# A change to a kernel

A Trainium2 kernel in raw Bass. Each change is traced through the code before it is run; then its result is given, and at the end why.

## The inputs

From the reference program:

~~~python
kernel_name = 'mk_xattn_seq_d2_seqx_r4_e37ab4'
~~~

The reference program's inputs, by name, type and shape:

~~~text
x: float32 [32, 128, 512]
ctx_2048: float32 [32, 128, 512]
mask_Bx1xSxS2_ff0: float32 [32, 1, 128, 128]
L0_xattn_w_qk: float32 [128, 128]
L0_xattn_w_v: float32 [128, 128]
L0_xattn_b_v: float32 [128]
L0_xattn_w_t: float32 [128, 128]
L0_xattn_b_t: float32 [128]
L1_xattn_Wq: float32 [512, 512]
L1_xattn_bq: float32 [512]
L1_xattn_Wk: float32 [512, 128]
L1_xattn_bk: float32 [128]
L1_xattn_Wv: float32 [512, 128]
L1_xattn_bv: float32 [128]
L1_xattn_Wo: float32 [512, 512]
L1_xattn_bo: float32 [512]
L1_xattn_gamma: float32 [512]
L1_xattn_beta: float32 [512]
~~~

## The kernel

This version passes the check below. Parts that the changes do not touch are left out, as marked.

~~~python
from contextlib import ExitStack
import numpy as np
import concourse.bass as bass
from concourse import mybir
F32 = mybir.dt.float32
F32R = mybir.dt.float32r
I32 = mybir.dt.int32
ALU = mybir.AluOpType
ACT = mybir.ActivationFunctionType
AX = mybir.AxisListType
P = 128
B = 32
PAIRS = B // 2
N = 512
KC = N // P
KV = 8
G = 4
HD = 16
SCALE = 0.25
COL_EPS = 1e-7
LN_EPS = 1e-6
# ... lines 22 to 25 left out
BW = P + 2
# ... lines 27 to 46 left out
WIDE_USES = (
# ... lines 48 to 50 left out
    ("tva12", 1), ("tva13", 1), ("mx20", 2), ("mx21", 2), ("mx22", 2), ("mx23", 2), ("mx30", 2), ("mx31", 2),
    ("mx32", 2), ("mx33", 2), ("wo1", 3), ("et0", 1), ("et1", 1), ("en11", 1), ("en12", 1), ("z0", 0),
    ("en13", 1), ("m", 2), ("b00", 1), ("b01", 1), ("st00", 2), ("st01", 2), ("st02", 2), ("st03", 2),
    ("st04", 2), ("k", 1), ("st05", 2), ("st06", 2), ("st07", 2), ("z1", 0), ("r0", 2), ("o00", 2), ("o01", 2),
    ("st10", 2), ("st11", 2), ("st12", 2), ("st13", 2), ("v", 1), ("st14", 2), ("st15", 2), ("b10", 1),
    ("b11", 1), ("st16", 2), ("r1", 2), ("st17", 2), ("o10", 2), ("o11", 2), ("vt", 1),
)
# ... lines 58 to 69 stand in the diff
    at, held = past
    held = {bank: (name, back + 1) for bank, (name, back) in held.items()}
    plan = {}
    for name, stage in uses:
        if stage in stages:
            bank = first + at
            plan[name] = (bank, *held.get(bank, (None, 0)))
            held[bank] = (name, 0)
            at = (at + 1) % slots
    return plan, (at, held)
def build_xattn(nc, x, ctx, mask, w_qk, w_v, w_t, b_t, Wq, Wk, Wv, Wo, bo, gamma, beta, columns, consts, out):
    es = ExitStack()
    with es:
        def sb(name, shape, dt=F32):
            return es.enter_context(nc.sbuf_tensor(name, shape, dt))
        def ps(name, shape):
            return es.enter_context(nc.psum_tensor(name, shape, F32))
# ... lines 87 to 103 left out
        att = sb("att", [P, 2, KC, N])
        setup = att[:].rearrange("p a b n -> p (a b n)")
# ... lines 106 to 113 left out
        wo_h = sb("wo_h", [P, G, N], F32R)
        wo_l = sb("wo_l", [P, G, N], F32R)
        bq_s = sb("bq_s", [P, G])
        bo_b = sb("bo_b", [P, N])
        gamma_b = sb("gamma_b", [P, N])
        beta_b = sb("beta_b", [P, N])
# ... lines 120 to 155 left out
        prob = sb("prob", [P, KV, G * P])
        sides = sb("sides", [P, 2, G * P])
        dens = sb("dens", [P, G * P])
        stage_o = prob[:, 0:G]
        stage_kv = x2[:].rearrange("p a j l -> p (a j l)").rearrange("p (w k c) -> p w k c", w=2, k=KC)
        all_masks = prob[:].rearrange("p k n -> p (k n)")
        res, outb = late[:, 0], late[:, 1]
# ... lines 163 to 168 stand in the diff
        yi = sb("yi", [P, 2], I32)
        banks = ps("banks", [P, GEN_SLOTS + WIDE_SLOTS, N])
        SEMS = dict(
            cw_copied=1, xh_done=2, x_split=2, yh_done=2, y_split=2, kb_done=1, kp_done=1, ta_done=4, tv_done=2, xrb_done=2, gam_done=2, out_ready=2, ln_var=6, ln_step=13,
            z_ps=2, tva_ps=8, et_ps=2, k_ps=1, v_ps=1, vt_ps=1, en_ps=8, b_ps=4,
            q_ps=4, r_ps=2, mx_ps=16, m_ps=1, st_ps=16, o_ps=4, wo_ps=2,
# ... lines 175 to 178 left out
            at_done=2, atl_done=2, res_done=2, bns_done=2, ln_sums=1, ln_guess=1,
        )
        sem = {k: es.enter_context(nc.semaphore(k)) for k in SEMS}
# ... lines 182 to 184 left out
        qstack_in = [es.enter_context(nc.semaphore(f"qstack_in{p}")) for p in range(KV // 2)]
        maxrow_in = es.enter_context(nc.semaphore("maxrow_in"))
        qstack_zeros = es.enter_context(nc.semaphore("qstack_zeros"))
        dens_in = es.enter_context(nc.semaphore("dens_in"))
        values_in = es.enter_context(nc.semaphore("values_in"))
        kstack_in = es.enter_context(nc.semaphore("kstack_in"))
        out_sem = [es.enter_context(nc.semaphore(f"out_done{j}")) for j in range(2)]
# ... lines 192 to 214 left out
        wo_high = es.enter_context(nc.semaphore("wo_high"))
        wo_ready = es.enter_context(nc.semaphore("wo_ready"))
# ... lines 217 to 225 stand in the diff
                return
            eng.wait_ge(sem[name], value)
        RELEASE = {}
        for j in range(2):
            RELEASE[f"z{j}"] = ("zl_done", j, 0)
            RELEASE[f"et{j}"] = ("etl_done", j, 1)
            RELEASE[f"r{j}"] = ("xr_done", j, 2)
# ... lines 233 to 255 left out
        def slot(plan, name):
            return plan[name][0]
        def wait_slot(eng, plan, name, i, have=None):
            _, prev, back = plan[name]
            if prev is not None:
                signal, n, stage = RELEASE[prev]
                if have is not None and have[0] == signal:
                    if (1 - back - stage) * SEMS[signal] + n <= have[1] * SEMS[signal] + have[2]:
                        return
                wait(eng, signal, i - back + 1 - stage, n)
# ... lines 266 to 272 left out
        LAST, past = plans((2, 3), past, LAST_GEN_USES, LAST_WIDE_USES)
        END, past = plans((3,), past, LAST_GEN_USES, LAST_WIDE_USES)
        block = es.enter_context(nc.Block())
        @block.sync
        def _(sp):
            def load_x(pair):
                sp.dma_start(xs[:], x[bass.ts(pair, 2)].rearrange("b c n -> c b n")).then_inc(x_in, 16)
            def load_y(pair):
                sp.dma_start(ys[:], ctx[bass.ts(pair, 2)].rearrange("b c n -> c b n")).then_inc(y_in, 16)
# ... lines 282 to 289 stand in the diff
                             outb[:, j:j + 1, :]).then_inc(out_sem[j], 16)
            def stack_q(q):
                if isinstance(q, int) and q == 0:
                    sp.wait_ge(qstack_zeros, 1)
                wait(sp, "qh_done", q, G - 1)
                wait(sp, "st_ps", q - 1, 15)
                for p in range(KV // 2):
# ... lines 297 to 299 left out
                wait(sp, "ql_done", q, G - 1)
# ... lines 301 to 303 left out
            def stack_maxima(q):
                wait(sp, "mrep_done", q, 0)
                sp.dma_start(qstack[96:P:MROW_STEP].rearrange("r p j g l -> r (p j g) l").bitcast(F32),
                             mrep[:].bitcast(F32)).then_inc(maxrow_in, 16)
            def gather_denominators(q, j):
                wait(sp, "side_done", q, 2 * j + 1)
                for odd in range(2):
                    sp.dma_start(dens[odd:P:2], sides[1 - odd:P:2, odd]).then_inc(dens_in, 16)
            def gather_values(q, j):
                sp.wait_ge(dens_in, (2 * q + j + 1) * 32)
                sp.dma_start(sides[1:P:2, 0], sides[1:P:2, 1]).then_inc(values_in, 16)
            def stack_k(i):
# ... lines 316 to 318 left out
                for p in range(KV // 2):
                    rows, heads = slice(32 * p, 32 * p + 32), slice(2 * p, 2 * p + 2)
# ... lines 321 to 369 left out
            def first_iteration(i, load_next, s1, s2, s3, setup=False):
                if s1:
                    next_mask(i)
                if load_next:
                    next_x(i)
                    next_y(i)
                if setup:
                    load_late_weights()
# ... lines 378 to 395 stand in the diff
            sp.dma_start(stage_kv[:, 0], Wk.rearrange("(k p) n -> p k n", p=P)).then_inc(wkv_in, 16)
            sp.dma_start(stage_kv[:, 1], Wv.rearrange("(k p) n -> p k n", p=P)).then_inc(wkv_in, 16)
            sp.dma_start(all_masks, mask.rearrange("b o l s -> (b o l s)").rearrange("(p f) -> p f", p=P)
                         ).then_inc(allmask_in, 16)
            first_iteration(0, True, True, False, False, setup=True)
            iteration(1, True, True, True, False)
            iteration(2, True, True, True, True)
# ... lines 403 to 410 stand in the diff
        def _(pool):
            one_col = one.broadcast_to([P, N])
# ... lines 413 to 417 left out
            def split_x(i, j):
# ... lines 419 to 421 left out
                nc.gpsimd.tensor_tensor(xh[:, j], xs[:, j], one_col, ALU.mult).then_inc(sem["xh_done"], 1)
# ... lines 423 to 444 left out
            def add_bias(i, j, h):
                wait(pool, "ta_raw", i, 4 * j + 2 * h + 1)
                part = ta[:, j, 2 * h:2 * h + 2, 0:X0]
                nc.gpsimd.tensor_tensor(part, part, cb_s[:].unsqueeze(1).broadcast_to([P, 2, X0]), ALU.add
                                        ).then_inc(sem["ta_done"], 1)
            def scale_values(i, j):
                wait(pool, "rowinv_done", i, j)
                wait(pool, "ta_done", i, 2 * j + 1)
                part = ta[:, j, :, 0:BW]
                nc.gpsimd.tensor_tensor(part, part, rowinv[:, j].unsqueeze(2).broadcast_to([P, KC, BW]), ALU.mult
# ... lines 455 to 461 stand in the diff
                wait(pool, "gam_done", q, j)
                nc.gpsimd.tensor_tensor(outb[:, j], outb[:, j], beta_b[:], ALU.add).then_inc(sem["out_ready"], 1)
            def variance(q):
                step = [0]
                def link(ins):
                    ins.then_inc(sem["ln_var"], 1)
                    wait(pool, "ln_var", q, step[0])
                    step[0] += 1
                op = nc.gpsimd.tensor_tensor
                v, t, dev = nv[:, 0], nv[:, 4], nv[:, 5]
                wait(pool, "bns_done", q, 1)
                wait(pool, "nrm_done", q - 1, 1)
# ... lines 474 to 482 left out
            def newton_root(q):
                step = [0]
                def link(ins):
                    ins.then_inc(sem["ln_step"], 1)
                    wait(pool, "ln_step", q, step[0])
                    step[0] += 1
                op = nc.gpsimd.tensor_tensor
                half, t, dev, shift = nv[:, 1], nv[:, 4], nv[:, 5], nv[:, 7]
# ... lines 491 to 496 left out
                op(shift, shift, nv[:, 6], ALU.mult).then_inc(sem["ln_step"], 1)
            def x2_low(i, j):
                wait(pool, "x2h_done", i, j)
                wait(pool, "v_ps", i, 0)
                nc.gpsimd.tensor_tensor(x2l[:, :, j], x2[:, :, j], x2h[:, :, j].bitcast(F32), ALU.subtract).then_inc(sem["x2l_done"], 1)
            def at_low(q, j):
                wait(pool, "ath_done", q, j)
                wait(pool, "wo_ps", q, j - 1)
                nc.gpsimd.tensor_tensor(atl[:], at[:].rearrange("p (g l) -> p g l", g=G), ath[:].bitcast(F32), ALU.subtract
                   ).then_inc(sem["atl_done"], 1)
# ... lines 507 to 546 left out
            def first_iteration(i, s1, s2, s3, split_next, setup=False):
# ... lines 548 to 565 left out
                if setup:
                    out_weights_low()
# ... lines 568 to 589 stand in the diff
            wait(pool, "yh_done", 0, 0)
            nc.gpsimd.tensor_tensor(yh[:, 1], ys[:, 1], one_col, ALU.mult).then_inc(sem["yh_done"], 1)
            wait(pool, "yh_done", 0, 1)
            wait(pool, "y_split", 0, 0)
            nc.gpsimd.tensor_tensor(yl[:, 1], ys[:, 1], yh[:, 1].bitcast(F32), ALU.subtract).then_inc(sem["y_split"], 1)
            pool.wait_ge(wt_copied, 1)
            nc.gpsimd.tensor_copy(cw_s[:, A0:X0], wtT_s).then_inc(cw_sides, 1)
            first_iteration(0, True, False, False, True, setup=True)
            pool.wait_ge(rows_in, 16 * 3)
            iteration(1, True, True, False, True)
            iteration(2, True, True, True, True)
# ... lines 601 to 608 stand in the diff
            pe.wait_ge(wqk_in, 16)
            mm(banks[:, GRAM_BANK, 0:P], wqk_s, wqk_s, start=True, stop=True).then_inc(gram_ps, 1)
# ... lines 611 to 613 left out
            def z_project(i, plan, j):
# ... lines 615 to 621 left out
                mm(o, gram_l[:], xh[:, j], start=False, stop=True).then_inc(sem["z_ps"], 1)
# ... lines 623 to 643 left out
            def attend(i, plan, j, h):
# ... lines 645 to 648 left out
                for half in range(2):
                    m = 2 * h + half
                    o = banks[:, slot(plan, name), half * 256:half * 256 + BW]
                    for n in range(KC):
                        last = mm(o, att[:, j, n, bass.ts(m, P)], ta[:, j, n, 0:BW], start=n == 0, stop=n == KC - 1)
                last.then_inc(sem["b_ps"], 1)
            def ctx_transpose(i, plan, j):
# ... lines 656 to 659 left out
                for k in range(KC):
                    last = nc.tensor.transpose(banks[:, slot(plan, name), bass.ts(k, P)], ys[:, j, bass.ts(k, P)], ident)
# ... lines 662 to 679 left out
            def q_project(q, plan, i, g):
                name = f"q{g}"
                if g == 0:
                    wait(pe, "x2l_done", q, 1)
                wait_slot(pe, plan, name, i)
                o = banks[:, slot(plan, name), 0:2 * P]
                for k in range(KC):
                    mm(o, wq_h[:, k, g], x2h[:, k], start=k == 0, stop=False)
                    mm(o, wq_h[:, k, g], x2l[:, k], start=False, stop=False)
                    last = mm(o, wq_l[:, k, g], x2h[:, k], start=False, stop=k == KC - 1)
                last.then_inc(sem["q_ps"], 1)
            def residual_transpose(q, plan, i, j):
                name = f"r{j}"
                wait(pe, "x2_done", q, j)
                wait_slot(pe, plan, name, i)
                for k in range(KC):
                    last = nc.tensor.transpose(banks[:, slot(plan, name), bass.ts(k, P)], x2[:, k, j], ident)
                last.then_inc(sem["r_ps"], 1)
# ... lines 698 to 717 left out
            def max_spread(q, plan, i):
                wait(pe, "mrow_done", q, 2)
                wait_slot(pe, plan, "m", i)
                mm(banks[:, slot(plan, "m"), 0:P], mrow[:].rearrange("x t o p j g -> x (t o p j g)"),
                   ident_r[:], start=True, stop=True).then_inc(sem["m_ps"], 1)
# ... lines 723 to 736 left out
            def values(q, plan, i, j, odd):
                name = f"o{j}{odd}"
                if j == 0 and odd == 0:
                    wait(pe, "v2_done", q, 3)
                wait(pe, "prob_done", q, 8 * j + 4 * odd + 3)
                wait_slot(pe, plan, name, i, have=("prob_done", -1, 8 * j + 4 * odd + 3))
                for p in range(KV // 2):
                    last = mm(banks[32 * p:32 * p + 32, slot(plan, name)], v2[:, j, 2 * p + odd], prob[:, 2 * p + odd],
                              start=True, stop=True, tile_position=(0, 32 * p))
                last.then_inc(sem["o_ps"], 1)
# ... lines 747 to 757 left out
                last.then_inc(sem["wo_ps"], 1)
# ... lines 759 to 846 left out
            def first_iteration(i, plan, s0, s1, s2, s3, masked):
# ... lines 848 to 868 left out
                if s0:
                    z_project(i, plan, 0)
                    z_project(i, plan, 1)
                if s1:
                    v_transpose(i, plan)
                    attend(i, plan, 0, 0)
# ... lines 875 to 919 stand in the diff
            mm(banks[:, SETUP_BANK, 0:P], wv_s, wtT_s, start=True, stop=True)
            mm(banks[:, SETUP_BANK, P:2 * P], b0_s.broadcast_to([P, P]), wtT_s, start=True, stop=True
# ... lines 922 to 926 left out
            def rest(masked):
# ... lines 928 to 933 left out
                with pe.Fori(3, PAIRS - 1) as i:
# ... lines 935 to 937 left out
                if masked:
                    pe.wait_ge(mask_in, (PAIRS - 1) * 16)
# ... lines 940 to 947 stand in the diff
                rest(False)
        @block.scalar
        def _(act):
            ident_f, copy_f, exp_f = ACT.Identity, ACT.Copy, ACT.Exp
            def z_high(i, plan, j):
                wait(act, "z_ps", i + 1, j)
                wait(act, "en_ps", i, 4 * j + 3)
                nc.scalar.activation(zh[:, j], banks[:, slot(plan, f"z{j}")], copy_f).then_inc(sem["zh_done"], 1)
            def exp_energy(i, plan, j, n):
# ... lines 957 to 959 left out
                wait(act, "b_ps", i - 1, 2 * j + 1)
                nc.scalar.activation(att[:, j, n], banks[:, slot(plan, f"en{j}{n}")], exp_f,
                                     bias=negmax[:, j, n:n + 1], accum_out=rowsum[:, j, n:n + 1]
# ... lines 963 to 974 left out
            def k_high(i, plan):
# ... lines 976 to 979 left out
                nc.scalar.activation(kh[:], banks[:, slot(plan, "k"), 0:2 * P].rearrange("p (j s) -> p j s", j=2),
                                     ident_f, bias=bk_s).then_inc(sem["kh_done"], 1)
            def v_biased(i, plan):
                wait(act, "v_ps", i, 0)
                wait(act, "vt_ps", i - 1, 0)
                nc.scalar.activation(vts[:], banks[:, slot(plan, "v"), 0:2 * P].rearrange("p (j s) -> p j s", j=2),
                                     ident_f, bias=bv_s).then_inc(sem["vts_done"], 1)
            def v_place(i, plan, j):
                wait(act, "vt_ps", i, 0)
                wait(act, "o_ps", i - 1, 3)
# ... lines 990 to 996 left out
            def x2_high(i, j):
                wait(act, "x2_done", i, j)
                wait(act, "v_ps", i, 0)
                nc.scalar.activation(x2h[:, :, j], x2[:, :, j], copy_f).then_inc(sem["x2h_done"], 1)
            def q_high(q, plan, g):
                wait(act, "q_ps", q, g)
                wait(act, "st_ps", q - 1, 15)
                nc.scalar.activation(qh[:, :, g], banks[:, slot(plan, f"q{g}"), 0:2 * P].rearrange("p (j l) -> p j l", j=2),
# ... lines 1005 to 1012 stand in the diff
                if p == 0:
                    wait(act, "o_ps", q, 2 * (j - 1) + odd)
                    if isinstance(q, int) and q == 0 and j == 0:
                        act.wait_ge(wo_ready, 1)
                nc.scalar.activation(prob[:, 2 * p + odd], banks[:, slot(plan, f"st{j}{kv}")], exp_f
# ... lines 1018 to 1025 stand in the diff
                wait(act, "wo_ps", q, j - 1)
                nc.scalar.activation(ath[:], at[:].rearrange("p (g l) -> p g l", g=G), copy_f
                                     ).then_inc(sem["ath_done"], 1)
            def normalise(q, j):
                wait(act, "ln_step", q, 12)
                store_before = q * 16
                if not isinstance(store_before, int) or store_before > 0:
                    act.wait_ge(out_sem[j], store_before)
                nc.scalar.activation(outb[:, j], res[:, j], ident_f, bias=nv[:, 7, j:j + 1], scale=nv[:, 6, j:j + 1]
                                     ).then_inc(sem["nrm_done"], 1)
# ... lines 1036 to 1129 left out
            def first_iteration(i, plan, s0, s1, s2, s3, setup=False):
# ... lines 1131 to 1160 left out
                if s0:
                    z_high(i, plan, 0)
                    z_high(i, plan, 1)
                if s1:
# ... lines 1165 to 1210 stand in the diff
                act.dma_start(dst, src).then_inc(w0_in, 16)
            act.wait_ge(one_ready, 1)
            nc.scalar.activation(warm[:], one[:], exp_f)
            act.wait_ge(x_in, 16)
            for j in range(2):
                nc.scalar.activation(xh[:, j], xs[:, j], copy_f).then_inc(sem["xh_done"], 1)
            act.wait_ge(y_in, 16)
            nc.scalar.activation(yh[:, 0], ys[:, 0], copy_f).then_inc(sem["yh_done"], 1)
# ... lines 1219 to 1221 left out
            nc.scalar.activation(cw_h[:], cw_s, copy_f).then_inc(cw_high, 1)
            first_iteration(0, FIRST, True, True, False, False, setup=True)
            iteration(1, SECOND, True, True, True, False)
            iteration(2, THIRD, True, True, True, True)
# ... lines 1226 to 1233 stand in the diff
            nc.vector.memset(cw_s[:, ONE:A0], 0.0)
            nc.vector.memset(cb_s[:, ONE:ONE + 1], 1.0)
            nc.vector.memset(cb_s[:, ONE + 1:ONE + 2], 0.0)
            dve.wait_ge(gram_ps, 1)
            cp(gram_h[:], banks[:, GRAM_BANK, 0:P]).then_inc(gram_high, 1)
            dve.wait_ge(gram_high, 1)
            tt(gram_l[:], banks[:, GRAM_BANK, 0:P], gram_h[:].bitcast(F32), ALU.subtract).then_inc(gram_ready, 1)
            def setup_splits():
                for j in range(2):
                    wait(dve, "xh_done", 0, j)
                    tt(xl[:, j], xs[:, j], xh[:, j].bitcast(F32), ALU.subtract).then_inc(sem["x_split"], 1)
                dve.wait_ge(wt_ps, 1)
                cp(wtT_s, banks[:, SETUP_BANK, 0:P]).then_inc(wt_copied, 1)
                wait(dve, "yh_done", 0, 0)
                tt(yl[:, 0], ys[:, 0], yh[:, 0].bitcast(F32), ALU.subtract).then_inc(sem["y_split"], 1)
# ... lines 1249 to 1319 left out
            def q_low(q, plan, g):
                wait(dve, "qh_done", q, g)
                wait(dve, "st_ps", q - 1, 15)
                stt(ql[:, :, g], banks[:, slot(plan, f"q{g}"), 0:2 * P].rearrange("p (j l) -> p j l", j=2),
                    bq_s[:, g:g + 1], qh[:, :, g].bitcast(F32), ALU.add, ALU.subtract).then_inc(sem["ql_done"], 1)
            def score_max(q, plan, g, p):
                wait(dve, "mx_ps", q, 4 * g + p)
                if g == 0 and p == 0:
                    wait(dve, "mrow_done", q - 1, 2)
                nc.vector.tensor_reduce(maxima[:, 0, :, p, :, g].rearrange("x o j -> x j o"),
                                        banks[:, slot(plan, f"mx{g}{p}")].rearrange("x (j o s) -> x j o s", j=2, o=2),
                                        AX.X, ALU.max, negate=True).then_inc(sem["max_done"], 1)
            def max_split(q):
# ... lines 1333 to 1341 left out
                with nc.allow_low_precision(reason="two addends whose difference is rounded once, as the low part"):
                    red(low, maxima[:].rearrange("x t o p j g -> x (o p j g) t"), AX.X, ALU.add).then_inc(sem["mrow_done"], 1)
            def max_rows(q, plan):
                wait(dve, "m_ps", q, 0)
                wait(dve, "st_ps", q - 1, 15)
                cp(mrep[:], banks[:, slot(plan, "m"), 0:P]).then_inc(sem["mrep_done"], 1)
            def inverse_denominators(q, j):
                dve.wait_ge(dens_in, (2 * q + j + 1) * 32)
                nc.vector.reciprocal(dens[:], dens[:]).then_inc(sem["dinv_done"], 1)
            def weigh_out(q, j):
                wait(dve, "dinv_done", q, j)
                dve.wait_ge(values_in, (2 * q + j + 1) * 16)
                wait(dve, "atl_done", q + j - 1, 1 - j)
                tt(at[:], sides[:, 0], dens[:], ALU.mult).then_inc(sem["at_done"], 1)
# ... lines 1356 to 1380 stand in the diff
                    energy_max(i, plan, 0, 0)
                    energy_max(i, plan, 0, 1)
                    energy_max(i, plan, 0, 2)
                    energy_max(i, plan, 0, 3)
                if s3:
                    inverse_denominators(i - 2, 1)
# ... lines 1387 to 1449 left out
            def first_iteration(i, plan, s0, s1, s2, s3, setup=False):
# ... lines 1451 to 1476 left out
                if s0:
                    z_low(i, plan, 0)
# ... lines 1479 to 1523 stand in the diff
            first_iteration(0, FIRST, True, True, False, False, setup=True)
            iteration(1, SECOND, True, True, True, False)
            iteration(2, THIRD, True, True, True, True)
# ... lines 1527 to 1535 stand in the diff
    for k in range(KV):
        c[HD * k:HD * (k + 1), C_KVMASK + k] = 1.0
# ... lines 1538 to 1542 left out
def kernel(x, ctx_2048, mask_Bx1xSxS2_ff0, L0_xattn_w_qk, L0_xattn_w_v, L0_xattn_b_v, L0_xattn_w_t, L0_xattn_b_t,
# ... lines 1544 to 1548 left out
    wo = np.asarray(L1_xattn_Wo).reshape(KV // 2, 2, G, HD, N).transpose(2, 0, 3, 1, 4).reshape(N, N)
# ... lines 1550 to 1564 left out
~~~

## The check

Each version is built for the chip and then run in the instruction-level simulator with its race detector on. The run must end, and the outputs must be finite and agree with the reference within bounds. A version can fail by a data race, a semaphore race, a deadlock, NaN or inf, wrong values, a read of memory that it has not written, or a refusal by the build. The simulator fills memory that was never written with NaN and refuses most reads of bytes that still belong to an earlier tile.

## Change 1, to the kernel above

~~~diff
--- before.py
+++ after.py
@@ -58,12 +58,12 @@
 LAST_GEN_USES = (
 )
 LAST_WIDE_USES = (
-    ("wo0", 3), ("q0", 2), ("q1", 2), ("mx00", 2), ("mx01", 2), ("mx02", 2), ("mx03", 2), ("q2", 2), ("q3", 2),
-    ("mx10", 2), ("mx11", 2), ("mx12", 2), ("mx13", 2), ("mx20", 2), ("mx21", 2), ("mx22", 2), ("mx23", 2),
-    ("mx30", 2), ("mx31", 2), ("mx32", 2), ("mx33", 2), ("wo1", 3), ("m", 2), ("st00", 2), ("st01", 2),
-    ("st02", 2), ("st03", 2), ("st04", 2), ("st05", 2), ("st06", 2), ("st07", 2), ("o00", 2), ("o01", 2),
-    ("st10", 2), ("st11", 2), ("st12", 2), ("st13", 2), ("st14", 2), ("st15", 2), ("st16", 2), ("st17", 2),
-    ("o10", 2), ("o11", 2), ("r0", 2), ("r1", 2),
+    ("r0", 2), ("r1", 2), ("q0", 2), ("q1", 2), ("mx00", 2), ("mx01", 2), ("mx02", 2), ("mx03", 2), ("q2", 2),
+    ("q3", 2), ("mx10", 2), ("mx11", 2), ("mx12", 2), ("mx13", 2), ("mx20", 2), ("mx21", 2), ("mx22", 2),
+    ("mx23", 2), ("mx30", 2), ("mx31", 2), ("mx32", 2), ("mx33", 2), ("wo0", 3), ("m", 2), ("wo1", 3),
+    ("st00", 2), ("st01", 2), ("st02", 2), ("st03", 2), ("st04", 2), ("st05", 2), ("st06", 2), ("st07", 2),
+    ("o00", 2), ("o01", 2), ("st10", 2), ("st11", 2), ("st12", 2), ("st13", 2), ("st14", 2), ("st15", 2),
+    ("st16", 2), ("st17", 2), ("o10", 2), ("o11", 2),
 )
 GEN_SLOTS, WIDE_SLOTS = 0, 8
 def ring(uses, first, slots, stages, past):
@@ -163,6 +163,11 @@
         at = sb("at", [P, N])
         ath = sb("ath", [P, G, P], F32R)
         atl = sb("atl", [P, G, P], F32R)
+        last_sides, last_dens, last_values = att[:, 0, 0:2], att[:, 0, 2], att[:, 1, 2:4]
+        last_res = att[:, 1, 0:2]
+        last_mv = sb("last_mv", [P, 2, 2])
+        last_nv = sb("last_nv", [P, 8, 2])
+        last_yi = sb("last_yi", [P, 2], I32)
         bns = sb("bns", [P, 2, 6])
         mv = sb("mv", [P, 2, 2])
         nv = sb("nv", [P, 8, 2])
@@ -217,9 +222,22 @@
         mask_sums_done = es.enter_context(nc.semaphore("mask_sums_done"))
         flag_marks = es.enter_context(nc.semaphore("flag_marks"))
         flags_in = es.enter_context(nc.semaphore("flags_in"))
-        last_rows = es.enter_context(nc.semaphore("last_rows"))
+        last_side = es.enter_context(nc.semaphore("last_side"))
+        last_inv = es.enter_context(nc.semaphore("last_inv"))
+        last_at = es.enter_context(nc.semaphore("last_at"))
+        last_ath = es.enter_context(nc.semaphore("last_ath"))
+        last_atl = es.enter_context(nc.semaphore("last_atl"))
+        last_means = [es.enter_context(nc.semaphore(f"last_mean{j}")) for j in range(2)]
+        last_step = es.enter_context(nc.semaphore("last_step"))
+        last_centred = [es.enter_context(nc.semaphore(f"last_centred{j}")) for j in range(2)]
+        last_scaled = [es.enter_context(nc.semaphore(f"last_scaled{j}")) for j in range(2)]
+        last_rows = [es.enter_context(nc.semaphore(f"last_rows{j}")) for j in range(2)]
         flag_ready = es.enter_context(nc.semaphore("flag_ready"))
         v2_ones = es.enter_context(nc.semaphore("v2_ones"))
+        def is_last(pair):
+            return isinstance(pair, int) and pair == PAIRS - 1
+        def rows_of(pair):
+            return last_res if is_last(pair) else res
         def wait(eng, name, pair, n):
             value = pair * SEMS[name] + (n + 1)
             if isinstance(value, int) and value <= 0:
@@ -282,8 +300,8 @@
             def load_mask(pair):
                 sp.dma_start(mk[:], mask[bass.ts(pair, 2)].rearrange("b o l s -> l (b o) s")).then_inc(mask_in, 16)
             def store(pair, j):
-                if j == 1 and isinstance(pair, int) and pair == PAIRS - 1:
-                    sp.wait_ge(last_rows, 3)
+                if is_last(pair):
+                    sp.wait_ge(last_rows[j], 1)
                 else:
                     wait(sp, "out_ready", pair, j)
                 sp.dma_start(out[bass.ds(pair * 2 + j, 1)].rearrange("b l h -> l b h"),
@@ -378,18 +396,24 @@
                     gather_flags()
                 if s1:
                     stack_k(i)
-            def last_iteration(i, load_next, s1, s2, s3, setup=False):
-                q = i - 1
-                if s2:
-                    stack_q(q)
-                    stack_maxima(q)
-                    gather_denominators(q, 0)
-                    gather_values(q, 0)
-                    gather_denominators(q, 1)
-                    gather_values(q, 1)
-                if s3:
-                    store(i - 2, 1)
-                    store(i - 2, 0)
+            def gather_last(j):
+                q = PAIRS - 1
+                side, den = (last_sides, last_dens) if j else (sides, dens)
+                for odd in range(2):
+                    wait(sp, "side_done", q, 2 * j + odd)
+                    sp.dma_start(den[odd:P:2], side[1 - odd:P:2, odd]).then_inc(dens_in, 16)
+                sp.wait_ge(last_side, j + 1)
+                sp.dma_start(last_values[1:P:2, j], side[1:P:2, 1]).then_inc(values_in, 16)
+            def last_pairs():
+                q = PAIRS - 1
+                stack_q(q)
+                stack_maxima(q)
+                gather_last(0)
+                gather_last(1)
+                store(q - 1, 0)
+                store(q - 1, 1)
+                store(q, 1)
+                store(q, 0)
             load_x(0)
             sp.dma_start(wqk_s, w_qk).then_inc(wqk_in, 16)
             load_y(0)
@@ -403,8 +427,7 @@
             with sp.Fori(3, PAIRS - 1) as i:
                 iteration(i, True, True, True, True)
             iteration(PAIRS - 1, False, True, True, True)
-            last_iteration(PAIRS, False, False, True, True)
-            last_iteration(PAIRS + 1, False, False, False, True)
+            last_pairs()
             for j in range(2):
                 sp.wait_ge(out_sem[j], 16 * PAIRS)
         @block.gpsimd
@@ -455,7 +478,8 @@
                                         ).then_inc(sem["tv_done"], 1)
             def residual_bias(q, j):
                 wait(pool, "xr_done", q, j)
-                nc.gpsimd.tensor_tensor(res[:, j], res[:, j], bo_b[:], ALU.add).then_inc(sem["xrb_done"], 1)
+                rows = rows_of(q)
+                nc.gpsimd.tensor_tensor(rows[:, j], rows[:, j], bo_b[:], ALU.add).then_inc(sem["xrb_done"], 1)
             def scale_shift(q, j):
                 wait(pool, "nrm_done", q, j)
                 nc.gpsimd.tensor_tensor(outb[:, j], outb[:, j], gamma_b[:], ALU.mult).then_inc(sem["gam_done"], 1)
@@ -568,22 +592,32 @@
                 if s1:
                     spread_k(i)
                     x2_low(i, 0)
-            def last_iteration(i, s1, s2, s3, split_next, setup=False):
-                q = i - 1
-                if s2:
-                    x2_low(q, 1)
-                if s3:
-                    at_low(i - 2, 1)
-                    variance(i - 2)
-                    newton_root(i - 2)
-                    scale_shift(i - 2, 0)
-                if s2:
-                    at_low(q, 0)
-                if s3 and (s1 or s2):
-                    scale_shift(i - 2, 1)
-                if s2:
-                    residual_bias(q, 0)
-                    residual_bias(q, 1)
+            def last_at_low(j, g):
+                pool.wait_ge(last_ath, 4 * j + g + 1)
+                wait(pool, "wo_ps", PAIRS - 1, j - 1)
+                nc.gpsimd.tensor_tensor(atl[:, g], at[:, bass.ts(g, P)], ath[:, g].bitcast(F32), ALU.subtract
+                                        ).then_inc(last_atl, 1)
+            def last_scale(j):
+                pool.wait_ge(last_centred[j], 1)
+                nc.gpsimd.tensor_tensor(outb[:, j], outb[:, j], gamma_b[:], ALU.mult).then_inc(last_scaled[j], 1)
+            def last_pairs():
+                q = PAIRS - 1
+                x2_low(q, 1)
+                at_low(q - 1, 1)
+                residual_bias(q, 0)
+                residual_bias(q, 1)
+                variance(q - 1)
+                newton_root(q - 1)
+                last_at_low(0, 0)
+                last_at_low(0, 1)
+                scale_shift(q - 1, 0)
+                last_at_low(0, 2)
+                last_at_low(0, 3)
+                scale_shift(q - 1, 1)
+                for g in range(G):
+                    last_at_low(1, g)
+                last_scale(0)
+                last_scale(1)
             pool.wait_ge(cst_in, 16)
             nc.gpsimd.tensor_copy(cw_s[:, X0:CW], ident).then_inc(cw_sides, 1)
             pool.wait_ge(y_in, 16)
@@ -601,8 +635,7 @@
             with pool.Fori(3, PAIRS - 1) as i:
                 iteration(i, True, True, True, True)
             iteration(PAIRS - 1, True, True, True, False)
-            last_iteration(PAIRS, False, True, True, False)
-            last_iteration(PAIRS + 1, False, False, True, False)
+            last_pairs()
         @block.tensor
         def _(pe):
             mm = nc.tensor.matmul
@@ -875,45 +908,43 @@
                     attend(i, plan, 0, 1)
                     attend(i, plan, 1, 0)
                     attend(i, plan, 1, 1)
-            def last_iteration(i, plan, s0, s1, s2, s3, masked):
-                q = i - 1
-                if s3:
-                    out_project(i - 2, plan, i, 0)
-                if s2:
-                    q_project(q, plan, i, 0)
-                    q_project(q, plan, i, 1)
-                    max_scores(q, plan, i, 0, masked)
-                    q_project(q, plan, i, 2)
-                    q_project(q, plan, i, 3)
-                    max_scores(q, plan, i, 1, masked)
-                    max_scores(q, plan, i, 2, masked)
-                    max_scores(q, plan, i, 3, masked)
-                if s3:
-                    out_project(i - 2, plan, i, 1)
-                if s2:
-                    max_spread(q, plan, i)
-                    scores(q, plan, i, 0, 0, masked)
-                    scores(q, plan, i, 0, 1, masked)
-                    scores(q, plan, i, 0, 2, masked)
-                    scores(q, plan, i, 0, 3, masked)
-                    scores(q, plan, i, 0, 4, masked)
-                    scores(q, plan, i, 0, 5, masked)
-                    scores(q, plan, i, 0, 6, masked)
-                    scores(q, plan, i, 0, 7, masked)
-                    values(q, plan, i, 0, 0)
-                    values(q, plan, i, 0, 1)
-                    scores(q, plan, i, 1, 0, masked)
-                    scores(q, plan, i, 1, 1, masked)
-                    scores(q, plan, i, 1, 2, masked)
-                    scores(q, plan, i, 1, 3, masked)
-                    scores(q, plan, i, 1, 4, masked)
-                    scores(q, plan, i, 1, 5, masked)
-                    scores(q, plan, i, 1, 6, masked)
-                    scores(q, plan, i, 1, 7, masked)
-                    values(q, plan, i, 1, 0)
-                    values(q, plan, i, 1, 1)
-                    residual_transpose(q, plan, i, 0)
-                    residual_transpose(q, plan, i, 1)
+            def last_out_project(j):
+                name = f"wo{j}"
+                wait_slot(pe, END, name, PAIRS + 1)
+                o = banks[:, slot(END, name)]
+                for g in range(G):
+                    pe.wait_ge(last_atl, 4 * j + g + 1)
+                    mm(o, ath[:, g], wo_h[:, g], start=g == 0, stop=False)
+                    mm(o, ath[:, g], wo_l[:, g], start=False, stop=False)
+                    last = mm(o, atl[:, g], wo_h[:, g], start=False, stop=g == G - 1)
+                last.then_inc(sem["wo_ps"], 1)
+            def last_pairs(masked):
+                i, q, plan = PAIRS, PAIRS - 1, LAST
+                residual_transpose(q, plan, i, 0)
+                residual_transpose(q, plan, i, 1)
+                q_project(q, plan, i, 0)
+                q_project(q, plan, i, 1)
+                max_scores(q, plan, i, 0, masked)
+                q_project(q, plan, i, 2)
+                q_project(q, plan, i, 3)
+                max_scores(q, plan, i, 1, masked)
+                max_scores(q, plan, i, 2, masked)
+                max_scores(q, plan, i, 3, masked)
+                out_project(q - 1, plan, i, 0)
+                max_spread(q, plan, i)
+                out_project(q - 1, plan, i, 1)
+                for kv in range(KV):
+                    scores(q, plan, i, 0, kv, masked)
+                values(q, plan, i, 0, 0)
+                values(q, plan, i, 0, 1)
+                for kv in range(KV):
+                    if kv == 6:
+                        pe.wait_ge(last_side, 1)
+                    scores(q, plan, i, 1, kv, masked)
+                values(q, plan, i, 1, 0)
+                values(q, plan, i, 1, 1)
+                last_out_project(0)
+                last_out_project(1)
             first_iteration(-1, START, True, False, False, False, False)
             pe.wait_ge(wt_copied, 1)
             pe.wait_ge(w0_in, 16 * 3)
@@ -940,8 +971,7 @@
                 iteration(PAIRS - 1, NEXT_TO_LAST, False, True, True, True, masked)
                 if masked:
                     pe.wait_ge(mask_in, PAIRS * 16)
-                last_iteration(PAIRS, LAST, False, False, True, True, masked)
-                last_iteration(PAIRS + 1, END, False, False, False, True, masked)
+                last_pairs(masked)
             with pe.If(any_mask > 0):
                 rest(True)
             with pe.Else():
@@ -1005,8 +1035,9 @@
                                      ident_f, bias=bq_s[:, g:g + 1]).then_inc(sem["qh_done"], 1)
             def residual(q, plan, j):
                 wait(act, "r_ps", q, j)
-                wait(act, "nrm_done", q - 1, j)
-                nc.scalar.activation(res[:, j], banks[:, slot(plan, f"r{j}")], copy_f).then_inc(sem["xr_done"], 1)
+                if not is_last(q):
+                    wait(act, "nrm_done", q - 1, j)
+                nc.scalar.activation(rows_of(q)[:, j], banks[:, slot(plan, f"r{j}")], copy_f).then_inc(sem["xr_done"], 1)
             def exp_scores(q, plan, j, kv):
                 wait(act, "st_ps", q, 8 * j + kv)
                 odd, p = kv // 4, kv % 4
@@ -1018,8 +1049,12 @@
                                      ).then_inc(sem["prob_done"], 1)
             def keep_sums(q, plan, j, odd):
                 wait(act, "o_ps", q, 2 * j + odd)
-                wait(act, "at_done", q, j - 1)
-                nc.scalar.activation(sides[:, odd], banks[:, slot(plan, f"o{j}{odd}")], copy_f
+                side = last_sides if is_last(q) and j == 1 else sides
+                if is_last(q) and j == 1:
+                    wait(act, "b_ps", q, 3)
+                else:
+                    wait(act, "at_done", q, j - 1)
+                nc.scalar.activation(side[:, odd], banks[:, slot(plan, f"o{j}{odd}")], copy_f
                                      ).then_inc(sem["side_done"], 1)
             def at_high(q, j):
                 wait(act, "at_done", q, j)
@@ -1165,46 +1200,41 @@
                     v_place(i, plan, 0)
                     v_place(i, plan, 1)
                     x2_high(i, 0)
-            def last_iteration(i, plan, s0, s1, s2, s3, setup=False):
-                q = i - 1
-                if s2:
-                    x2_high(q, 1)
-                    q_high(q, plan, 0)
-                    q_high(q, plan, 1)
-                    q_high(q, plan, 2)
-                    q_high(q, plan, 3)
-                if s3:
-                    at_high(i - 2, 1)
-                if s2:
-                    exp_scores(q, plan, 0, 0)
-                    exp_scores(q, plan, 0, 1)
-                    exp_scores(q, plan, 0, 2)
-                    exp_scores(q, plan, 0, 3)
-                    exp_scores(q, plan, 0, 4)
-                    exp_scores(q, plan, 0, 5)
-                    exp_scores(q, plan, 0, 6)
-                    exp_scores(q, plan, 0, 7)
-                    keep_sums(q, plan, 0, 0)
-                    keep_sums(q, plan, 0, 1)
-                if s3:
-                    normalise(i - 2, 0)
-                if s2:
-                    exp_scores(q, plan, 1, 0)
-                    exp_scores(q, plan, 1, 1)
-                    exp_scores(q, plan, 1, 2)
-                    exp_scores(q, plan, 1, 3)
-                    exp_scores(q, plan, 1, 4)
-                    exp_scores(q, plan, 1, 5)
-                    exp_scores(q, plan, 1, 6)
-                    exp_scores(q, plan, 1, 7)
-                if s3 and (s1 or s2):
-                    normalise(i - 2, 1)
-                if s2:
-                    keep_sums(q, plan, 1, 0)
-                    keep_sums(q, plan, 1, 1)
-                    at_high(q, 0)
-                    residual(q, plan, 0)
-                    residual(q, plan, 1)
+            def last_at_high(j, g):
+                act.wait_ge(last_at, 4 * j + g + 1)
+                wait(act, "wo_ps", PAIRS - 1, j - 1)
+                nc.scalar.activation(ath[:, g], at[:, bass.ts(g, P)], copy_f).then_inc(last_ath, 1)
+            def last_centre(j):
+                act.wait_ge(last_means[j], 2)
+                act.wait_ge(out_sem[j], (PAIRS - 1) * 16)
+                nc.scalar.activation(outb[:, j], last_res[:, j], ident_f, bias=last_nv[:, 0, j:j + 1]
+                                     ).then_inc(last_centred[j], 1)
+            def last_pairs():
+                q, plan = PAIRS - 1, LAST
+                x2_high(q, 1)
+                residual(q, plan, 0)
+                residual(q, plan, 1)
+                for g in range(G):
+                    q_high(q, plan, g)
+                at_high(q - 1, 1)
+                for kv in range(KV):
+                    exp_scores(q, plan, 0, kv)
+                keep_sums(q, plan, 0, 0)
+                keep_sums(q, plan, 0, 1)
+                for kv in range(KV):
+                    exp_scores(q, plan, 1, kv)
+                last_at_high(0, 0)
+                normalise(q - 1, 0)
+                keep_sums(q, plan, 1, 0)
+                last_at_high(0, 1)
+                keep_sums(q, plan, 1, 1)
+                last_at_high(0, 2)
+                normalise(q - 1, 1)
+                last_at_high(0, 3)
+                for g in range(G):
+                    last_at_high(1, g)
+                last_centre(0)
+                last_centre(1)
             act.dma_start(cst[:], consts).then_inc(cst_in, 16)
             act.dma_start(wt_s, w_t).then_inc(wt_in, 16)
             for dst, src in ((wv_s, w_v), (cols[:], columns), (cb_s[:, A0:A0 + P], b_t.partition_broadcast(P))):
@@ -1226,8 +1256,7 @@
             with act.Fori(3, PAIRS - 1) as i:
                 iteration(i, FULL, True, True, True, True)
             iteration(PAIRS - 1, NEXT_TO_LAST, False, True, True, True)
-            last_iteration(PAIRS, LAST, False, False, True, True)
-            last_iteration(PAIRS + 1, END, False, False, False, True)
+            last_pairs()
         @block.vector
         def _(dve):
             tt, stt, cp = nc.vector.tensor_tensor, nc.vector.scalar_tensor_tensor, nc.vector.tensor_copy
@@ -1356,25 +1385,61 @@
             def residual_add(q, plan, j):
                 wait(dve, "wo_ps", q, j)
                 wait(dve, "xrb_done", q, j)
-                tt(res[:, j], banks[:, slot(plan, f"wo{j}")], res[:, j], ALU.add).then_inc(sem["res_done"], 1)
+                rows = rows_of(q)
+                tt(rows[:, j], banks[:, slot(plan, f"wo{j}")], rows[:, j], ALU.add).then_inc(sem["res_done"], 1)
             def row_statistics(q, j):
                 wait(dve, "res_done", q, j)
                 wait(dve, "ln_var", q - 1, 5)
-                nc.vector.bn_stats(bns[:, j], res[:, j]).then_inc(sem["bns_done"], 1)
+                nc.vector.bn_stats(bns[:, j], rows_of(q)[:, j]).then_inc(sem["bns_done"], 1)
             def root_guess(q):
                 wait(dve, "ln_var", q, 5)
                 nc.vector.tensor_scalar(yi[:], nv[:, 0].bitcast(I32), -0.5, 1597463007.0, ALU.mult, ALU.add
                                         ).then_inc(sem["ln_guess"], 1)
-            def finish_last_rows():
-                q = PAIRS - 1
-                wait(dve, "ln_step", q, 12)
-                dve.wait_ge(out_sem[1], q * 16)
-                nc.vector.tensor_scalar(outb[:, 1], res[:, 1], nv[:, 6, 1:2], nv[:, 7, 1:2], ALU.mult, ALU.add
-                                        ).then_inc(last_rows, 1)
-                dve.wait_ge(last_rows, 1)
-                tt(outb[:, 1], outb[:, 1], gamma_b[:], ALU.mult).then_inc(last_rows, 1)
-                dve.wait_ge(last_rows, 2)
-                tt(outb[:, 1], outb[:, 1], beta_b[:], ALU.add).then_inc(last_rows, 1)
+            def keep_last_values(j):
+                wait(dve, "o_ps", PAIRS - 1, 2 * j)
+                cp(last_values[:, j], banks[:, slot(LAST, f"o{j}0")]).then_inc(last_side, 1)
+            def last_weigh(j, g):
+                q, den, c = PAIRS - 1, last_dens if j else dens, bass.ts(g, P)
+                if g == 0:
+                    dve.wait_ge(dens_in, (2 * q + j + 1) * 32)
+                nc.vector.reciprocal(den[:, c], den[:, c]).then_inc(last_inv, 1)
+                if g == 0:
+                    dve.wait_ge(values_in, (2 * q + j + 1) * 16)
+                if j == 0:
+                    wait(dve, "atl_done", q - 1, 1)
+                else:
+                    dve.wait_ge(last_atl, g + 1)
+                dve.wait_ge(last_inv, 4 * j + g + 1)
+                tt(at[:, c], last_values[:, j, c], den[:, c], ALU.mult).then_inc(last_at, 1)
+            def last_mean(j):
+                wait(dve, "bns_done", PAIRS - 1, j)
+                tt(last_mv[:, j], bns[:, j, 1:3], bns[:, j, 4:6], ALU.add).then_inc(last_means[j], 1)
+                dve.wait_ge(last_means[j], 1)
+                nc.vector.tensor_scalar(last_nv[:, 0, j:j + 1], last_mv[:, j, 0:1], -0.5, None, ALU.mult
+                                        ).then_inc(last_means[j], 1)
+            def last_root():
+                step = [0]
+                def link(ins):
+                    ins.then_inc(last_step, 1)
+                    step[0] += 1
+                    dve.wait_ge(last_step, step[0])
+                tsc = nc.vector.tensor_scalar
+                dev, v, half, t = (last_nv[:, k] for k in (1, 2, 3, 4))
+                link(tt(dev, bns[:, :, 1], bns[:, :, 4], ALU.subtract))
+                link(stt(t, dev, 0.25, dev, ALU.mult, ALU.mult))
+                link(stt(dev, last_mv[:, :, 1], 1.0 / N, t, ALU.mult, ALU.add))
+                link(tsc(v, dev, LN_EPS, None, ALU.add))
+                link(tsc(half, v, -0.5, None, ALU.mult))
+                link(tsc(last_yi[:], v.bitcast(I32), -0.5, 1597463007.0, ALU.mult, ALU.add))
+                for old, new in ((last_yi[:].bitcast(F32), last_nv[:, 5]), (last_nv[:, 5], last_nv[:, 6]),
+                                 (last_nv[:, 6], last_nv[:, 7])):
+                    link(tt(t, old, old, ALU.mult))
+                    link(tt(dev, t, half, ALU.mult))
+                    link(stt(new, dev, 1.5, old, ALU.add, ALU.mult))
+            def last_out(j):
+                dve.wait_ge(last_scaled[j], 1)
+                stt(outb[:, j], outb[:, j], last_nv[:, 7, j:j + 1], beta_b[:], ALU.mult, ALU.add
+                    ).then_inc(last_rows[j], 1)
             def iteration(i, plan, s0, s1, s2, s3, setup=False):
                 q = i - 1
                 if s1:
@@ -1479,45 +1544,41 @@
                     z_low(i, plan, 1)
                 if s1:
                     layer0_out(i, plan, 1)
-            def last_iteration(i, plan, s0, s1, s2, s3, setup=False):
-                q = i - 1
-                if s3:
-                    inverse_denominators(i - 2, 1)
-                    weigh_out(i - 2, 1)
-                if s2:
-                    q_low(q, plan, 0)
-                if s3:
-                    residual_add(i - 2, plan, 0)
-                if s2:
-                    score_max(q, plan, 0, 0)
-                    score_max(q, plan, 0, 1)
-                    score_max(q, plan, 0, 2)
-                    q_low(q, plan, 1)
-                    q_low(q, plan, 2)
-                    score_max(q, plan, 0, 3)
-                    score_max(q, plan, 1, 0)
-                    score_max(q, plan, 1, 1)
-                    q_low(q, plan, 3)
-                    score_max(q, plan, 1, 2)
-                    score_max(q, plan, 1, 3)
-                    score_max(q, plan, 2, 0)
-                    score_max(q, plan, 2, 1)
-                    score_max(q, plan, 2, 2)
-                    score_max(q, plan, 2, 3)
-                    score_max(q, plan, 3, 0)
-                    score_max(q, plan, 3, 1)
-                    score_max(q, plan, 3, 2)
-                    score_max(q, plan, 3, 3)
-                    max_split(q)
-                    max_rows(q, plan)
-                if s3:
-                    row_statistics(i - 2, 0)
-                    residual_add(i - 2, plan, 1)
-                    row_statistics(i - 2, 1)
-                    root_guess(i - 2)
-                if s2:
-                    inverse_denominators(q, 0)
-                    weigh_out(q, 0)
+            def last_pairs():
+                q, plan = PAIRS - 1, LAST
+                inverse_denominators(q - 1, 1)
+                weigh_out(q - 1, 1)
+                q_low(q, plan, 0)
+                q_low(q, plan, 1)
+                for p in range(KV // 2):
+                    score_max(q, plan, 0, p)
+                q_low(q, plan, 2)
+                for p in range(KV // 2):
+                    score_max(q, plan, 1, p)
+                q_low(q, plan, 3)
+                for g in (2, 3):
+                    for p in range(KV // 2):
+                        score_max(q, plan, g, p)
+                max_split(q)
+                max_rows(q, plan)
+                for j in range(2):
+                    residual_add(q - 1, plan, j)
+                    row_statistics(q - 1, j)
+                root_guess(q - 1)
+                keep_last_values(0)
+                for g in range(3):
+                    last_weigh(0, g)
+                keep_last_values(1)
+                last_weigh(0, 3)
+                for g in range(G):
+                    last_weigh(1, g)
+                for j in range(2):
+                    residual_add(q, END, j)
+                    row_statistics(q, j)
+                    last_mean(j)
+                last_root()
+                last_out(1)
+                last_out(0)
             setup_splits()
             first_iteration(-1, START, True, False, False, False)
             setup_columns()
@@ -1527,9 +1588,7 @@
             with dve.Fori(3, PAIRS - 1) as i:
                 iteration(i, FULL, True, True, True, True)
             iteration(PAIRS - 1, NEXT_TO_LAST, False, True, True, True)
-            last_iteration(PAIRS, LAST, False, False, True, True)
-            last_iteration(PAIRS + 1, END, False, False, False, True)
-            finish_last_rows()
+            last_pairs()
 def shape_constants():
     c = np.zeros((P, C_ALL), np.float32)
     c[:, C_ID:C_ID + P] = np.eye(P)
~~~

### Trace

1. Hunks in order.
 - LAST_WIDE_USES: r0, r1 move to the front; wo0 sits before m, and wo1 after it. Eight-slot ring of PSUM banks.
 - Buffers: last_sides, last_dens, last_values and last_res alias `att`; last_mv, last_nv and last_yi are new, about 88 bytes a partition.
 - Semaphores: last_rows is split in two; about 13 more are added.
 - SP: store waits on last_rows[j]; gather_last; last_pairs.
 - Pool: rows_of in residual_bias; last_at_low, last_scale.
 - PE: last_out_project, last_pairs.
 - ACT: residual, keep_sums, last_at_high, last_centre.
 - DVE: keep_last_values, last_weigh, last_mean, last_root, last_out.

2. Alias shapes. `att` is [P, 2, 4, 512]. last_sides = att[:,0,0:2], last_dens = att[:,0,2], last_res = att[:,1,0:2], last_values = att[:,1,2:4]. These are disjoint. All are F32, and the last three tiles are tiny, so space does not bind.

3. Do the first writes of att come after the last attend reads (pair 15)? last_res is written by ACT `residual(15)`, which waits `r_ps`. PE issues the residual transposes after every attend in its stream, matmuls complete in program order, and r_ps follows them. last_sides waits `b_ps, q, 3`. last_values(0) by DVE waits o_ps, later on PE. last_dens is written by a DMA after side_done. All are ordered after the b_ps reads. ACT wrote att itself through exp_energy, before PE read it. Closed.

4. Does r0 at the ring front deadlock? PE residual_transpose waits x2_done(15,j), produced in iteration 15's DVE work (layer0_out), and wait_slot on the previous bank owners. Those are from iteration 15's NEXT_TO_LAST plan, evacuated by work that engines issue in iteration 15. ACT runs x2_high(15,1), then residual, then q_high; x2_high needs x2_done. PE's q_project needs x2l_done, from Pool `x2_low(q,1)`, first in Pool's order. Pool then does at_low(14,1), which waits ath_done(14,1): ACT at_high(14,1) after q_high 0–3. q_high needs st_ps(14,15), q_ps and banks. DVE weigh_out(14,1) needs dens_in from gather_denominators(14,1), which iteration 15 on SP must hold; the old last_iteration also left it there. Closed.

5. PE ring: 45 uses with 8 slots. Order index: r0 0, r1 1, q0 2, q1 3, mx00–03 4–7, q2 8, q3 9, mx10–13 10–13, mx20–23 14–17, mx30–33 18–21, wo0 22, m 23, wo1 24, st00–07 25–32, o00 33, o01 34, st10–17 35–42, o10 43, o11 44. END then has wo0 45 and wo1 46. PE issue order matches: out_project 0, max_spread, out_project 1. q2 reuses r0's bank and waits xr_done(15,0); ACT does residual before q_high. q3 waits for r1. mx10 takes q0's bank and waits for ql, or whatever RELEASE names. DVE order is q_low 0, q_low 1, maxima 00–03, q_low 2, maxima 1x, q_low 3. mx12 (index 12) needs mx00. mx20 (14) needs mx02. mx22 (16) needs q2, and mx23 (17) needs q3, released by q_low(3), which DVE runs after mx13. mx13 is index 13, earlier than 17. No cycle.

6. wo0 at 22 reuses index 14 (mx20). m at 23 reuses mx21. out_project(14,0) waits for atl(14,0) from iteration 15. wo1 needs atl(14,1) from Pool. DVE runs max_split and max_rows before residual_add; max_spread precedes wo1 on PE. max_rows needs m_ps, and m needs wo0 issued, which needs no DVE work. st05 (30) reuses wo0's bank and waits res_done(14,0); st06 reuses m; st07 reuses wo1's bank and waits res_done(14,1). residual_add(14,0) waits xrb_done(14,0), by iteration 15 as earlier. row_statistics(14) waits ln_var(13,5). Fine.

7. o00 (33) reuses st00 (25), and o01 reuses st01. Could keep_last_values collide with ACT? `last_values[:, j]` copies bank o{j}0 on DVE while ACT's keep_sums reads the same o{j}0 bank; both wait on the same o_ps value. `wait(dve, "o_ps", PAIRS-1, 2*j)` against `wait(act, "o_ps", q, 2*j + odd)` with odd=0: DVE and ACT may read one bank × quadrant at the same time. Does anything order them? For j=0, ACT's keep_sums(0,0) comes after eight exp_scores; DVE's keep_last_values follows root_guess, which waits ln_var(14,5). Pool's variance(14) waits bns_done from DVE itself; neither refers to side_done. SP's side_done wait orders only the DMA. The Trainium skill's PSUM page states that ACT and DVE reads in one bank × quadrant raise a collision, reads included. But does the check count reads against reads as a race? The task's race definition names a PSUM bank conflict among the races, so this is a serious suspicion.

8. Is there an indirect order for j=0? DVE's preceding waits: row_statistics (DVE), residual_add(14,1) waits wo_ps, root_guess waits ln_var(14,5). Pool before variance does residual_bias(15,*), waiting on xr_done from early ACT, and at_low(14,1). None follows keep_sums(0,0). Conversely ACT's keep_sums(0,0) waits o_ps and at_done(15,-1), that is at_done(14,1), early in DVE. So the pair is unordered. For j=1, DVE's keep_last_values(1) waits o_ps(15,2); it follows last_weigh(0,0..2), whose values_in depends on side_done(15,0..1). ACT's keep_sums(1,0) waits o_ps(15,2) and b_ps, after last_at_high(0,0) and normalise(14,0). Also unordered, and both wake from the same semaphore value.

9. The bank's release is a second question. o00 is at index 33, and index 41 (st16) reuses it. RELEASE for o00 is in lines left out, probably side_done; the added `if kv == 6: pe.wait_ge(last_side, 1)` precedes st16, so the DVE read is covered. o10 (43) and o11 (44) are followed only by wo0 45 (bank of 37, st12) and wo1 46 (bank of 38, st13). Closed.

10. sides, at and ath. gather_last(0) fills odd rows of last_values after last_side≥1, so the DVE copy precedes the overwrite. side is `sides` for j=0, whose odd partitions hold the other head. at[:, c] for j=0 is written after atl_done(14,1), which follows ath reading at(14,1). For j=1, last_atl≥g+1 means Pool has read at's chunk g, after ath. ath rewritten for j=1 waits wo_ps(15,0). For j=0, `wo_ps, 15, -1` is wo_ps(14,1). Good.

11. Deadlock among the tails. ACT last_at_high(0,0) needs last_at 1: DVE last_weigh(0,0), needing dens_in from keep_sums(0,*), earlier on ACT, and last_side 1. normalise(14,0) needs ln_step 13 from Pool newton_root, before last_at_low. PE st16 needs last_side. exp_scores(1,6) on ACT needs st16: DVE supplies last_side before anything depending on ACT's later work. keep_last_values(1) needs o10, which needs prob_done(1,0–3), then ACT exps before last_at_high. DVE's last_weigh(0,3) comes after it, while ACT needs last_at 4 only after keep_sums(1,1). No cycle.

12. Semaphore counts. bns for pair 15 waits ln_var(14,5). out_sem[j] reaches 240 only after store(14,j); SP issues those before store(15). outb is rewritten after that wait. dens_in for j=1: (2·15+2)·32=1024, cumulative. gather_last(1) may start while j=0's are in flight, but its side_done waits follow keep_sums(1,*); j=0's values DMA could still be outstanding. DVE waits dens_in ≥ 992 for j=0: could j=1's increments contribute? side_done(15,2) follows ACT's last_at_high(0,0), which needs last_at 1, thus j=0's dens_in and values_in both waited. Ordered.

13. bn_stats fields 1 and 4 are means, 2 and 5 are sums of squared deviations (M2); last_mv[:,j,0]=m1+m2, times −0.5 is the negated mean. Variance = (M2a+M2b)/512 + 0.25·dev². half=−0.5v; y(1.5−0.5vy²), three times, ends in last_nv 7. last_out multiplies by y after gamma, then adds beta. dev slot 1 and nv slot 0 stay apart. last_root's first reads of bns and last_mv(1): bns(15,1) was waited by last_mean(1), and last_mv[:,1] by last_means≥1. last_out reads nv 7 after link. Sound.

14. Forecast: the values and deadlock traces close. The remaining exposure is simultaneous ACT and DVE reading of banks o00 and o10. A detector that orders conflicting accesses by writes would pass read/read pairs. The passing kernel's own pattern bears on this: q_high waits `q_ps` and reads bank q{g}, and q_low waits `qh_done` before reading it, because it needs qh, so that gives no evidence. For o10, DVE may reach its wait long after ACT, yet nothing enforces that. The bank conflict is possible on any schedule where both are ready, and it is the leading forecast.

Verdict before the run: it fails with a data race (chance of passing: 42 in 100).

### Result

The version failed with a data race.

~~~text
PsumBankConflict: PSUM bank conflict (core 0): DVE READ(banks) and the earlier Activation READ(banks) both use PSUM bank 2, partitions 0-31, and nothing orders them: the earlier instruction is Activation instruction #925 and engine DVE is only synchronized with Activation instructions through #920.
Prior Instruction I-5935 : ACT Activation wait:S[at_done]>=30 out=[dt.float32@sides_set:[[1024, 128], [1, 512]]] in=[dt.float32@banks_set+1024:[[4096, 128], [1, 512]], 0, 1, 0] func=ActivationFunctionType.Copy  update:S[side_done]++1
Current Instruction I-6897 : DVE TensorCopy wait:S[o_ps]>=61 out=[dt.float32@att_set+3072:[[4096, 128], [1, 512]]] in=[dt.float32@banks_set+1024:[[4096, 128], [1, 512]]]  update:S[last_side]++1
~~~

## Trying a fix

Steps 7 and 8 found this: I-5935 is keep_sums(15,0,0), with at_done>=30, and I-6897 is keep_last_values(0), with o_ps>=61, both reading bank 2. The DVE copy must also wait for side_done; placed in keep_last_values, that wait mends j=1 too.

~~~diff
--- before.py
+++ after.py
@@ -1398,4 +1398,5 @@
             def keep_last_values(j):
                 wait(dve, "o_ps", PAIRS - 1, 2 * j)
+                wait(dve, "side_done", PAIRS - 1, 2 * j)
                 cp(last_values[:, j], banks[:, slot(LAST, f"o{j}0")]).then_inc(last_side, 1)
             def last_weigh(j, g):
~~~

Each DVE copy now follows the completed ACT read of its bank, and PE's last_side wait before st16 still covers reuse. The new risk is a deadlock at j=1: keep_sums(1,0) follows last_at_high(0,0), which needs only the first last_at, and normalise(14,0), fed by root_guess; DVE issues both sources earlier. No semaphore or space is added. A fault in the tail that the run never reached remains the main doubt. Chance of passing: 86 in 100.

The patched version passed the check.

The run confirms that the copies and the rest of the tail pass with the added wait. The patch cures the fault and gives up the forbidden overlap of the two reads, and also the order in which the DVE copy goes first. The `o_ps` wait is now redundant, since `keep_sums` itself waits for it. The forecast's "needs only the first last_at" is false: `last_at_high(0,0)` also has `wait(act, "wo_ps", PAIRS - 1, j - 1)`, that is wo_ps(14,1).

## Why change 1 failed

The rule that decides is in the message and on the Trainium skill's PSUM page: two engines in one bank and 32-partition quadrant must be ordered, reads against reads included. Before the change, the printed code read the o banks on the Activation engine alone, through `keep_sums`, so no second reader had to be ordered.

On a chip the fault is real where the reads overlap: that page reports ACT-read with DVE-read colliding, with an error and mostly wrong data. No chip run is shown for this kernel.

The trace in hindsight. Two statements go too far. Step 6 says that issuing wo0 "needs no DVE work", yet by the same step wo0 takes the bank of mx20, which `score_max` reads on DVE; that read stands before `max_split` in DVE's order, so no cycle follows. Step 7 says that the race definition names a PSUM bank conflict, while the check as printed says only "a data race". Steps 7 and 8 decided it: their finding that nothing orders the two reads holds. The open doubt of steps 7 and 14, whether a read against a read counts, is settled by the message. The o10 pair of step 8 is likely the same fault; the message names only o00, and the patched version orders both pairs. Steps 4, 6 and 9 lean on left-out lines, such as "probably side_done"; step 13 rests on an assumed field layout for `bn_stats`.

To carry over. When a change gives a second engine an access to a PSUM bank, check that a wait, or a chain of waits, orders it against the first engine's accesses to the same bank and 32-partition quadrant: a shared wait on the producing matmul does not, and two reads also collide.
